# A change to a kernel

A Trainium2 kernel in Tile for eight cores. Each change is traced through the code before it is run; then its result is given, and at the end why.

## The inputs

From the reference program:

~~~python
kernel_name = 'mk_conv_preact_d2_conv_nchw512_53fb84'
~~~

The reference program's inputs, by name, type and shape, before any split over the cores:

~~~text
x: bfloat16 [8, 512, 64, 64]
L0_conv_w_q: bfloat16 [512, 512]
L0_conv_w_off1: bfloat16 [64]
L0_conv_b_off1: bfloat16 [64]
L0_conv_w_off2: bfloat16 [2, 64]
L0_conv_w_kv: bfloat16 [1024, 512]
L0_conv_w_out: bfloat16 [512, 512]
L0_conv_b_out: bfloat16 [512]
L1_conv_conv_w: bfloat16 [32, 512]
L1_conv_conv_b: bfloat16 [32]
L1_conv_dw_w: bfloat16 [32, 1, 3, 3]
L1_conv_dw_b: bfloat16 [32]
L1_conv_fc1_w: bfloat16 [256, 1024]
L1_conv_fc1_b: bfloat16 [256]
L1_conv_fc2_w: bfloat16 [1024, 256]
L1_conv_fc2_b: bfloat16 [1024]
L1_conv_de_w: bfloat16 [32, 1, 3, 3]
L1_conv_de_b: bfloat16 [32]
L1_conv_out_w: bfloat16 [512, 32]
L1_conv_out_b: bfloat16 [512]
~~~

## The kernel

This version passes the check below. Parts that the changes do not touch are left out, as marked.

~~~python
import contextlib
import numpy as np
from concourse import mybir, bass
from concourse.libnrt import (
    PhysicalAddress,
    get_dma_mask_from_physical,
    logical_to_physical_core_id,
)
BF = mybir.dt.bfloat16
F32 = mybir.dt.float32
U32 = mybir.dt.uint32
ACT = mybir.ActivationFunctionType
OP = mybir.AluOpType
AX = mybir.AxisListType
POOL = mybir.EngineType.Pool
NC_ = 8
GROUPS = [list(range(8))]
def input_shard_spec():
    return {}
def kernel(tc, ins, outs):
    nc = tc.nc
    out = outs[0]
    oc_view = out.rearrange("b c h w -> b c (h w)")
    ins = {n: h[:] for n, h in ins.items()}
    x = ins["x"]
    pid = nc.partition_id()
    tabs = [nc.dram_tensor(f"tab{m}", [8192, 64], BF) for m in range(4)]
# ... lines 28 to 33 left out
    for jt in range(2):
# ... lines 35 to 50 left out
    ):
        pa = stack.enter_context(tc.sbuf_pool(name="pa", bufs=1))
        wrk = pa
        nc.scalar.preload_act_table_set("natural_log_exp_and_others")
        def psS():
            return ps.tile([128, 1024], F32, name="S", tag="S")
        def psO():
            return ps.tile([128, 512], F32, name="O", tag="O")
        def psZ():
            return ps.tile([128, 512], F32, name="Z", tag="Z", bufs=1)
        def psW():
            return ps.tile([128, 512], F32, name="W", tag="W", bufs=1)
        ident_f = pa.tile([128, 128], F32, name="ident_f")
        nc.scalar.dma_start(out=ident_f[:], in_=ident_d[:])
        blk_f = cst.tile([128, 128], F32, name="blk_f")
        nc.scalar.dma_start(out=blk_f[:], in_=blk_d[:])
        xf = cst.tile([128, 4, 4096], BF, name="xf")
        xs = x[bass.ds(pid, 1)].rearrange("b (k p) h w -> p (b k) (h w)", p=128)
        wq_n = pa.tile([128, 4, 512], BF, name="wq_n")
        for k in range(4):
            for h in range(2):
                nc.sync.dma_start(out=xf[:, k, h * 2048 : h * 2048 + 2048], in_=xs[:, k, h * 2048 : h * 2048 + 2048])
            if k == 1:
                nc.sync.dma_start(out=wq_n[:], in_=ins["L0_conv_w_q"].rearrange("(t p) c -> p t c", p=128))
        woff1 = pa.tile([128, 1], F32, name="woff1")
        boff1 = pa.tile([128, 1], F32, name="boff1")
        w2b = pa.tile([128, 4], F32, name="w2b")
# ... lines 78 to 87 left out
        base_t = pa.tile([128, 32], F32, name="base_t")
        nc.sync.dma_start(out=base_t[:], in_=base_d[:])
        goff_t = pa.tile([128, 16], F32, name="goff_t")
        nc.sync.dma_start(out=goff_t[:], in_=goff_d[:])
        wkv_n = pa.tile([128, 8, 512], BF, name="wkv_n")
        nc.sync.dma_start(out=wkv_n[:], in_=ins["L0_conv_w_kv"].rearrange("(t p) c -> p t c", p=128))
        wo_n = pa.tile([128, 4, 512], BF, name="wo_n")
        nc.sync.dma_start(out=wo_n[:], in_=ins["L0_conv_w_out"].rearrange("(t p) c -> p t c", p=128))
        convw_n = pa.tile([32, 512], BF, name="convw_n")
        nc.sync.dma_start(out=convw_n[:], in_=ins["L1_conv_conv_w"])
        outw_n = pa.tile([128, 4, 32], BF, name="outw_n")
# ... lines 99 to 101 left out
        f1_n = pa.tile([128, 2, 160], BF, name="f1_n")
# ... lines 103 to 105 left out
        f2a_n = pa.tile([128, 256], BF, name="f2a_n")
        f2b_n = pa.tile([32, 256], BF, name="f2b_n")
        nc.sync.dma_start(out=f2a_n[:], in_=ins["L1_conv_fc2_w"][bass.ds(n0, 128), :])
        nc.sync.dma_start(out=f2b_n[:], in_=ins["L1_conv_fc2_w"][bass.ds(n1, 32), :])
        mask = cst.tile([128, 1], F32, name="mask")
        nc.sync.dma_start(out=mask[:], in_=msk_d[bass.ds(pid, 1), :].rearrange("o p -> p o"))
        f2brow = cst.tile([128, 160], BF, name="f2brow")
# ... lines 113 to 115 left out
        dwb = cst.tile([32, 1], F32, name="dwb")
        nc.gpsimd.dma_start(out=dwb[:], in_=ins["L1_conv_dw_b"].unsqueeze(1))
        dww = pa.tile([128, 9], BF, name="dww")
# ... lines 119 to 122 left out
        dew = pa.tile([128, 9], BF, name="dew")
        outb = cst.tile([128, 4], F32, name="outb")
        bout = cst.tile([128, 4], F32, name="bout")
        f1b = cst.tile([128, 2], F32, name="f1b")
        convb = cst.tile([32, 1], F32, name="convb")
        deb = cst.tile([32, 1], BF, name="deb")
# ... lines 129 to 137 left out
        ident = cst.tile([128, 128], BF, name="ident")
        nc.vector.tensor_copy(ident[:], ident_f[:])
        blk2_f = cst.tile([128, 128], F32, name="blk2_f")
        nc.vector.tensor_scalar(blk2_f[:], blk_f[:], 1.0 / 4096.0, None, op0=OP.mult)
        ones = cst.tile([128, 64], BF, name="ones")
        nc.gpsimd.memset(ones[:], 1.0)
        wqT = pa.tile([128, 4, 512], BF, name="wqT")
        wkvT = pa.tile([128, 4, 1024], BF, name="wkvT")
        woT = cst.tile([128, 4, 512], BF, name="woT")
        flip = [0]
        def evac(dst, src):
            flip[0] ^= 1
            if flip[0]:
                nc.vector.tensor_copy(dst, src)
            else:
                nc.scalar.copy(dst, src)
        def transpose_weight(dst, src, nt):
            for t0 in range(0, nt, 4):
                for k in range(4):
                    pt = ps.tile([128, 1024], BF, name="TO", tag="O")
                    for t in range(4):
                        nc.tensor.transpose(
                            pt[:, t * 128 : t * 128 + 128], src[:, t0 + t, k * 128 : k * 128 + 128], ident[:]
                        )
                    evac(dst[:, k, t0 * 128 : t0 * 128 + 512], pt[:, 0:512])
        transpose_weight(wqT, wq_n, 4)
        NB = 5
        st_b = pa.tile([128, 4, NB, 6], F32, name="st_b")
        mv = cst.tile([128, 4, 2], F32, name="mv")
        sa = cst.tile([128, 4], F32, name="sa")
        sq = cst.tile([128, 4], F32, name="sq")
        ND = NB * 512
        for k in range(4):
            for s in range(NB):
                nc.vector.bn_stats(st_b[:, k, s, :], xf[:, k, s * 512 : s * 512 + 512])
            junk = pa.tile([128, 4096 - ND], BF, name="junk", bufs=1)
            nc.scalar.activation(junk[:], xf[:, k, ND:], ACT.Copy, accum_out=sa[:, k : k + 1])
            junk2 = pa.tile([128, 4096 - ND], BF, name="junk2", tag="junk", bufs=1)
            nc.scalar.activation(junk2[:], xf[:, k, ND:], ACT.Square, accum_out=sq[:, k : k + 1])
            nc.vector.bn_aggr(mv[:, k, :], st_b[:, k].rearrange("p s d -> p (s d)"))
        me = cst.tile([128, 2, 4], F32, name="me")
        tmp4 = cst.tile([128, 4], F32, name="tmp4")
# ... lines 180 to 186 left out
        def group_norm(me_ap, ab, eps, wrk):
            pg = psW()
            nc.tensor.matmul(pg[:, 0:8], lhsT=blk_f[:], rhs=me_ap, start=True, stop=True)
            gs = wrk.tile([128, 2, 4], F32, name="gs")
            nc.vector.tensor_copy(gs[:].rearrange("p a b -> p (a b)"), pg[:, 0:8])
            t1 = wrk.tile([128, 4], F32, name="t1")
            nc.vector.tensor_tensor(t1[:], gs[:, 0, :], gs[:, 0, :], op=OP.mult)
            nc.vector.scalar_tensor_tensor(t1[:], gs[:, 1, :], eps, t1[:], op0=OP.add, op1=OP.subtract)
            nc.scalar.activation(t1[:], t1[:], ACT.Ln)
            nc.scalar.activation(ab[:, 0, :], t1[:], ACT.Exp, scale=-0.5)
            nc.vector.scalar_tensor_tensor(ab[:, 1, :], gs[:, 0, :], -1.0, ab[:, 0, :], op0=OP.mult, op1=OP.mult)
            return pg
        ab1 = cst.tile([128, 2, 4], F32, name="ab1")
        group_norm(me[:].rearrange("p a b -> p (a b)"), ab1, 1e-5, pa)
        for k in range(4):
            if k == 1:
                nc.scalar.activation(
                    xf[:, k, :], xf[:, k, :], ACT.Identity, bias=ab1[:, 1, k : k + 1], scale=ab1[:, 0, k : k + 1]
                )
            else:
                nc.vector.tensor_scalar(
                    xf[:, k, :], xf[:, k, :], ab1[:, 0, k : k + 1], ab1[:, 1, k : k + 1], op0=OP.mult, op1=OP.add
                )
        transpose_weight(wkvT, wkv_n, 8)
        transpose_weight(woT, wo_n, 4)
        cwT = cst.tile([128, 4, 32], BF, name="cwT")
        pt = ps.tile([128, 512], BF, name="T", tag="W", bufs=1)
        for k in range(4):
            nc.tensor.transpose(pt[:, k * 32 : k * 32 + 32], convw_n[:, k * 128 : k * 128 + 128], ident[0:32, 0:32])
        nc.vector.tensor_copy(cwT[:].rearrange("p a b -> p (a b)"), pt[:, 0:128])
        ow_rep = pa.tile([128, 4, 4, 32], BF, name="ow_rep")
        nc.vector.tensor_copy(ow_rep[:], outw_n[:].unsqueeze(2).broadcast_to([128, 4, 4, 32]))
        pt = ps.tile([128, 512], BF, name="T", tag="W", bufs=1)
        for t in range(4):
            nc.tensor.transpose(pt[:, t * 128 : t * 128 + 128], ow_rep[:, t].rearrange("p s c -> p (s c)"), ident[:])
        ow4 = pa.tile([128, 512], BF, name="ow4")
        nc.vector.tensor_copy(ow4[:], pt[:])
        pb = psW()
        for t in range(4):
            nc.tensor.matmul(
                pb[:, t : t + 1], lhsT=ow4[0:32, t * 128 : t * 128 + 128], rhs=deb[:], start=True, stop=True
            )
        cb = cst.tile([128, 4], F32, name="cb")
        nc.vector.tensor_tensor(cb[:], pb[:, 0:4], outb[:], op=OP.add)
        tap = pa.tile([128, 4], F32, name="tap")
# ... lines 232 to 244 left out
        owp = cst.tile([128, 4, 512], BF, name="owp")
        for ph in range(4):
            nc.vector.tensor_scalar(owp[:, ph, :], ow4[:], tap[:, ph : ph + 1], None, op0=OP.mult)
        f1a = cst.tile([128, 256], BF, name="f1a")
        f1e = cst.tile([32, 256], BF, name="f1e")
        pt = ps.tile([128, 512], BF, name="T", tag="W", bufs=1)
        for t in range(2):
            nc.tensor.transpose(pt[:, t * 128 : t * 128 + 128], f1_n[:, t, 0:128], ident[:])
            nc.tensor.transpose(pt[0:32, 256 + t * 128 : 256 + t * 128 + 128], f1_n[:, t, 128:160], ident[:])
        nc.vector.tensor_copy(f1a[:], pt[:, 0:256])
        nc.vector.tensor_scalar(f1e[:], pt[0:32, 256:512], mask[0:32, :], None, op0=OP.mult)
        f2T = cst.tile([128, 2, 160], BF, name="f2T")
        pt = ps.tile([128, 512], BF, name="T", tag="W", bufs=1)
        for t in range(2):
            nc.tensor.transpose(pt[:, t * 160 : t * 160 + 128], f2a_n[:, t * 128 : t * 128 + 128], ident[:])
            nc.tensor.transpose(
                pt[:, t * 160 + 128 : t * 160 + 160], f2b_n[:, t * 128 : t * 128 + 128], ident[0:32, 0:32]
            )
        ptv = pt[:, 0:320].rearrange("p (t n) -> p t n", t=2)
        nc.vector.tensor_copy(f2T[:, :, 0:128], ptv[:, :, 0:128])
        nc.vector.tensor_scalar(f2T[:, :, 128:160], ptv[:, :, 128:160], mask[:], None, op0=OP.mult)
        nc.vector.tensor_scalar(f2brow[:, 128:160], f2brow[:, 128:160], mask[:], None, op0=OP.mult)
        diag = cst.tile([128, 9, 32], BF, name="diag")
# ... lines 268 to 274 left out
        cws = [cst.tile([128, 4, 64], BF, name=f"cws{i}") for i in range(2)]
        for i in range(2):
            nc.gpsimd.memset(cws[i][:], 0.0)
        ybz = cst.tile([128, 1], F32, name="ybz")
        nc.gpsimd.memset(ybz[:], 0.0)
        ypad = [cst.tile([128, 10, 66], BF, name=f"ypad{i}") for i in range(2)]
        ystk = [cst.tile([128, 4, 32], BF, name=f"ystk{i}") for i in range(2)]
# ... lines 282 to 284 left out
        kvT = pa.tile([128, 2, 512], BF, name="kvT")
        kvf = pa.tile([128, 4, 256], BF, name="kvf")
        qcs = [cst.tile([128, 8, 512], BF, name=f"qc{m}") for m in range(4)]
        qts, gats = {}, {}
        def q_table(m, tbs):
            if 0 in tbs:
                qts[m] = pa.tile([128, 32, 128], BF, name="qt", bufs=4)
            qt = qts[m]
            tv = tabs[m][:].rearrange("(p t g) c -> p (t g c)", p=128, g=2)
            for tb in tbs:
                pS = psS()
                for t in range(8):
                    tt = tb * 8 + t
                    for k in range(4):
                        nc.tensor.matmul(
                            pS[:, t * 128 : t * 128 + 128],
                            lhsT=xf[:, k, tt::32],
                            rhs=wqT[:, k, m * 128 : m * 128 + 128],
                            start=(k == 0),
                            stop=(k == 3),
                        )
                nc.scalar.copy(qt[:, tb * 8 : tb * 8 + 8, :].rearrange("p t c -> p (t c)"), pS[:])
                if tb % 2:
                    lo = (tb - 1) * 1024
                    nc.sync.dma_start(
                        out=tv[:, lo : lo + 2048], in_=qt[:].rearrange("p t c -> p (t c)")[:, lo : lo + 2048]
                    )
        def q_gather(m):
            gat = pa.tile([128, 2, 2, 2, 3, 64], BF, name="gat", bufs=2)
            for jt in range(2):
                for g in range(2):
                    for r in range(2):
                        q = ((jt * 4 + m) * 2 + g) * 2 + r
                        nc.gpsimd.indirect_dma_start(
                            gat[:, jt, g, r].rearrange("p a c -> p (a c)"),
                            None,
                            tabs[m][:],
                            bass.IndirectOffsetOnAxis(ap=idx[:, q : q + 1], axis=0),
                        )
            gats[m] = gat
        def q_sum(m):
            gat = gats[m]
            for jt in range(2):
                q0 = (jt * 4 + m) * 2
                wv = wc[:, q0 : q0 + 2].rearrange("p g r c -> p (g r) c").unsqueeze(3).broadcast_to([128, 4, 2, 64])
                pr = pa.tile([128, 2, 4, 64], BF, name="pr", bufs=2)
                nc.vector.tensor_tensor(
                    pr[:].rearrange("p g (r a) c -> p (g r) a c", a=2),
                    gat[:, jt, :, :, 0:3:2, :].rearrange("p g r a c -> p (g r) a c"),
                    wv,
                    op=OP.mult,
                )
                h2 = pa.tile([128, 2, 2, 64], BF, name="h2", bufs=2)
                nc.vector.tensor_tensor(h2[:], pr[:, :, 0:2, :], pr[:, :, 2:4, :], op=OP.add)
                nc.vector.tensor_tensor(
                    kvT[:, jt, m * 128 : m * 128 + 128].rearrange("p (g c) -> p g c", g=2),
                    h2[:, :, 0, :],
                    h2[:, :, 1, :],
                    op=OP.add,
                )
        def q_feats(m):
            pt = ps.tile([128, 512], BF, name="T", tag="W", bufs=1)
            for jt in range(2):
                nc.tensor.transpose(
                    pt[:, jt * 128 : jt * 128 + 128], kvT[:, jt, m * 128 : m * 128 + 128], ident[:]
                )
            nc.vector.tensor_copy(kvf[:, m, :], pt[:, 0:256])
        def q_exchange(m, cc):
            qs = pa.tile([128, 8, 512], BF, name="qs", bufs=2)
            qv = qs[:].rearrange("c r (p t) -> c t (r p)", t=32)
            for tb in range(4):
                pt = ps.tile([128, 1024], BF, name="TO", tag="O")
                for t in range(8):
                    nc.tensor.transpose(pt[:, t * 128 : t * 128 + 128], qts[m][:, tb * 8 + t, :], ident[:])
                cp = nc.vector.tensor_copy if tb % 2 else nc.scalar.copy
                cp(qv[:, tb * 8 : tb * 8 + 8, :], pt[:].rearrange("c (t p) -> c t p", t=8))
            cc.remote_dma_broadcast_einops(qcs[m][:], qs[:], remote_sem=cc.sems[m], rearrange="R P S F -> S P R F")
            cc.wait_inc(cc.sems[m], 16, acquire=[qcs[m][:]])
        kv_mine = cst.tile([128, 4, 512], BF, name="kv_mine")
        pkv = {}
        def kv_part(m):
            if m == 0:
                pkv["k"], pkv["v"] = psS(), psS()
            pk, pv = pkv["k"], pkv["v"]
            for jt in range(2):
                nc.tensor.matmul(
                    pv[:, jt * 512 : jt * 512 + 512],
                    lhsT=kvf[:, m, jt * 128 : jt * 128 + 128],
                    rhs=wkvT[:, m, 512:1024],
                    start=(m == 0),
                    stop=(m == 3),
                )
            if m == 3:
                for ot in range(4):
                    for k in range(4):
                        nc.tensor.matmul(
                            pk[:, ot * 256 : ot * 256 + 256],
                            lhsT=wkvT[:, k, ot * 128 : ot * 128 + 128],
                            rhs=kvf[:, k, :],
                            start=(k == 0),
                            stop=(k == 3),
                        )
        def kv_store():
            pk, pv = pkv["k"], pkv["v"]
            nc.vector.tensor_scalar(
                kv_mine[:, :, 0:256], pk[:].rearrange("p (m j) -> p m j", m=4), 0.125, None, op0=OP.mult
            )
            nc.scalar.copy(
                kv_mine[:, :, 256:512].rearrange("p m (t c) -> p t m c", t=2),
                pv[:].rearrange("p (t m c) -> p t m c", t=2, m=4),
            )
        with tc.collective(replica_groups=GROUPS, shared_outs=[t[:] for t in qcs], sems=4) as cc:
            with tc.manual_schedule():
                xds = xf[:].rearrange("p k (h w) -> p k h w", w=64)
                tg = pa.tile([128, 4, 256], F32, name="tg")
                for m2 in range(2):
                    pq = psO()
                    for mm in range(2):
                        m = m2 * 2 + mm
                        for k in range(4):
                            nc.tensor.matmul(
                                pq[:, mm * 256 : mm * 256 + 256],
                                lhsT=wqT[:, k, m * 128 : m * 128 + 128],
                                rhs=xds[:, k, ::4, ::4],
                                start=(k == 0),
                                stop=(k == 3),
                            )
                    nc.scalar.activation(
                        tg[:, 2 * m2 : 2 * m2 + 2, :].rearrange("p a b -> p (a b)"), pq[:], ACT.Gelu, bias=boff1[:], scale=woff1[:]
                    )
                q_table(0, [0])
                po = psW()
                for jt in range(2):
                    for m in range(4):
                        c0 = (jt * 4 + m) * 4
                        nc.tensor.matmul(
                            po[:, c0 : c0 + 4], lhsT=tg[:, m, jt * 128 : jt * 128 + 128], rhs=w2b[:], start=True, stop=True
                        )
                off = pa.tile([128, 32], F32, name="off")
                th = nc.scalar.activation(off[:], po[:, 0:32], ACT.Tanh)
                pl = nc.scalar.preload_act_table_set("natural_log_exp_and_others")
                tc.add_manual_dep(
                    pl.ins,
                    th.ins.name,
                    mybir.DependencyInfo(mybir.DependencyClass.Sync, mybir.DependencyReason.DATA),
                    reason="table set for the attention phase",
                )
                pp = pa.tile([128, 32], F32, name="pp")
                nc.vector.scalar_tensor_tensor(pp[:], off[:], 4.0 * 64.0 / 15.0, base_t[:], op0=OP.mult, op1=OP.add)
                fl = pa.tile([128, 32], F32, name="fl")
                nc.vector.tensor_scalar(fl[:], pp[:], -0.5, 0.0, op0=OP.add, op1=OP.max)
                nc.vector.tensor_scalar(fl[:], fl[:], 62.0, 8388608.0, op0=OP.min, op1=OP.add)
                nc.vector.tensor_scalar(fl[:], fl[:], -8388608.0, None, op0=OP.add)
                flv = fl[:].rearrange("p (q d) -> p q d", d=2)
                idf = pa.tile([128, 16, 2], F32, name="idf")
                nc.vector.scalar_tensor_tensor(idf[:, :, 0], flv[:, :, 0], 64.0, flv[:, :, 1], op0=OP.mult, op1=OP.add)
                nc.vector.scalar_tensor_tensor(idf[:, :, 0], idf[:, :, 0], 2.0, goff_t[:], op0=OP.mult, op1=OP.add)
                nc.vector.tensor_scalar(idf[:, :, 1], idf[:, :, 0], 128.0, None, op0=OP.add)
                idx = pa.tile([128, 32], U32, name="idx")
                nc.vector.tensor_copy(idx[:], idf[:].rearrange("p a b -> p (a b)"))
                wt = pa.tile([128, 2, 32], F32, name="wt")
                nc.vector.tensor_tensor(wt[:, 0, :], fl[:], pp[:], op=OP.subtract)
                nc.vector.tensor_scalar(wt[:, 1, :], wt[:, 0, :], 1.0, None, op0=OP.add)
                wneg = pa.tile([128, 2, 32], F32, name="wneg")
                nc.vector.tensor_scalar(wneg[:], wt[:], -1.0, None, op0=OP.mult)
                nc.vector.tensor_tensor(wt[:], wt[:], wneg[:], op=OP.max)
                nc.vector.tensor_scalar(wt[:], wt[:], -1.0, 1.0, op0=OP.mult, op1=OP.add)
                nc.vector.tensor_scalar(wt[:], wt[:], 0.0, None, op0=OP.max)
                wtv = wt[:].rearrange("p n (q d) -> p n q d", d=2)
                wc = pa.tile([128, 16, 2, 2], BF, name="wc")
                for r in range(2):
                    for c in range(2):
                        nc.vector.tensor_tensor(wc[:, :, r, c], wtv[:, r, :, 0], wtv[:, c, :, 1], op=OP.mult)
                q_table(0, [1, 2, 3])
                q_gather(0)
                q_table(1, [0, 1, 2, 3])
                q_gather(1)
                q_table(2, [0, 1, 2, 3])
                q_gather(2)
                q_table(3, [0, 1])
                q_sum(0)
                q_feats(0)
                q_table(3, [2, 3])
                q_gather(3)
                q_exchange(0, cc)
                q_sum(1)
                q_feats(1)
                q_exchange(1, cc)
                q_exchange(2, cc)
                q_sum(2)
                q_feats(2)
                kv_part(0)
                kv_part(1)
                q_exchange(3, cc)
                kv_part(2)
                q_sum(3)
                q_feats(3)
                kv_part(3)
                kv_store()
        xkv = xf[:].rearrange("p m (b n) -> p m b n", n=512)
        with tc.collective(replica_groups=GROUPS, shared_outs=[xf[:]], sems=4) as cc:
            for m in range(4):
                cc.remote_dma_broadcast_einops(
                    xkv[:, m], kv_mine[:, m, :], remote_sem=cc.sems[m], repeat="R p f -> S p R f"
                )
                cc.wait_inc(cc.sems[m], 16, acquire=[xkv[:, m]])
        stack.close()
        wrk = stack.enter_context(tc.sbuf_pool(name="pb", bufs=2, reuse_waits="tile"))
        x2s, sts, y1s, atts, Ps, SS, heads = {}, {}, {}, {}, {}, {}, {}
        NST = 7
        stg = [wrk.tile([128, 7, 512], BF, name=f"stg{i}", bufs=1) for i in range(NST)]
        yas = [wrk.tile([128, 8, 64], F32, name=f"ya{i}", bufs=1) for i in range(2)]
        salls = [wrk.tile([128, 8, 8], F32, name=f"sall{i}", bufs=1) for i in range(8)]
        def S(b, m):
            P = wrk.tile([128, 2, 2, 512], BF, name="P", tag="P", bufs=3)
# ... lines 500 to 511 left out
        def Z(b, m):
            P = Ps[b, m]
# ... lines 514 to 523 left out
            lz = wrk.tile([128, 512], F32, name="lz", bufs=1)
            nc.scalar.activation(lz[:], pZ[:], ACT.Ln)
            rz = wrk.tile([128, 512], F32, name="rz")
            nc.scalar.activation(rz[:], lz[:], ACT.Exp, scale=-1.0)
            Ps[b, m] = (P, rz)
        def O(b, m):
            P, rz = Ps.pop((b, m))
            if m == 0:
                atts[b] = wrk.tile([128, 4, 512], BF, name="att", bufs=1)
# ... lines 533 to 544 left out
        def X(b):
            xc = wrk.tile([128, 4, 512], BF, name="xc", bufs=5)
            nc.sync.dma_start(
                out=xc[:], in_=x[b].rearrange("(k p) h w -> p k (h w)", p=128)[:, :, bass.ds(pid * 512, 512)]
            )
            x2s[b] = xc
        def W(b, ots):
            x2 = x2s[b]
            att = atts[b]
            if 0 in ots:
                sts[b] = wrk.tile([128, 2, 4], F32, name="st")
# ... lines 556 to 575 left out
        def Wsq(b):
            st, x2 = sts[b], x2s[b]
            for ot in range(4):
                jk = wrk.tile([128, 512], BF, name="jk")
# ... lines 580 to 591 left out
        def Wsend(b):
            st = sts[b]
            sa_ = salls[b]
            cc.remote_dma_broadcast_einops(
                sa_[:], st[:].rearrange("p a b -> p (a b)"), remote_sem=cc.sems[b], repeat="R p f -> S p R f"
            )
            done = 4 * (b - 2) + 1
            if done > 0:
                for d in copied[done - 1]:
                    after(cc.last_trigger, d, "slots free")
            cc.wait_inc(cc.sems[b], 16, acquire=[sa_[:]])
            sts[b] = sa_
        def H1a(b):
            me2 = wrk.tile([128, 8], F32, name="me2")
            nc.vector.tensor_reduce(out=me2[:], in_=sts[b][:].rearrange("p r f -> p f r"), op=OP.add, axis=AX.X)
            heads[b] = me2
        def H1b(b):
            me2 = heads[b]
            pg = psW()
            nc.tensor.matmul(pg[:, 0:8], lhsT=blk2_f[:], rhs=me2[:], start=True, stop=True)
            gs = wrk.tile([128, 2, 4], F32, name="gs")
            nc.vector.tensor_copy(gs[:].rearrange("p a b -> p (a b)"), pg[:, 0:8])
            t1 = wrk.tile([128, 4], F32, name="t1")
            nc.vector.tensor_tensor(t1[:], gs[:, 0, :], gs[:, 0, :], op=OP.mult)
            nc.vector.scalar_tensor_tensor(t1[:], gs[:, 1, :], 1e-5, t1[:], op0=OP.add, op1=OP.subtract)
            heads[b] = pg, gs, t1
        def H1c(b):
            pg, gs, t1 = heads[b]
            ab = wrk.tile([128, 2, 4], F32, name="ab2")
            nc.scalar.activation(t1[:], t1[:], ACT.Ln)
            nc.scalar.activation(ab[:, 0, :], t1[:], ACT.Exp, scale=-0.5)
            nm = wrk.tile([128, 4], BF, name="nm")
            nc.vector.scalar_tensor_tensor(nm[:], gs[:, 0, :], -1.0, ab[:, 0, :], op0=OP.mult, op1=OP.mult)
            cw = cws[b % 2]
            nc.vector.tensor_tensor(cw[:, :, 0:32], cwT[:], ab[:, 0, :].unsqueeze(2).broadcast_to([128, 4, 32]), op=OP.mult)
            heads[b] = cw, nm, pg
# ... lines 628 to 643 left out
        def H3(b):
# ... lines 645 to 657 left out
            ydc = wrk.tile([32, 160], BF, name="ydc")
# ... lines 659 to 661 left out
        def H4(b):
            ydc = heads[b]
            pt = ps.tile([128, 512], BF, name="T", tag="W", bufs=1)
            nc.tensor.transpose(pt[:, 0:32], ydc[:, 0:128], ident[0:32, 0:32])
            nc.tensor.transpose(pt[0:32, 32:64], ydc[:, 128:160], ident[0:32, 0:32])
            yd = wrk.tile([128, 2, 32], BF, name="yd")
            nc.vector.tensor_copy(yd[:, 0, :], pt[:, 0:32])
            nc.vector.tensor_copy(yd[0:32, 1, :], pt[0:32, 32:64])
            heads[b] = yd
        def H5(b):
# ... lines 672 to 688 left out
            y1 = wrk.tile([128, 64], F32, name="y1")
# ... lines 690 to 697 left out
        def T2a(b):
            ysum = wrk.tile([128, 64], F32, name="ysum")
            nc.vector.tensor_reduce(out=ysum[:], in_=y1s[b][:].rearrange("p r f -> p f r"), op=OP.add, axis=AX.X)
            yr = wrk.tile([128, 2, 4, 32], BF, name="yr")
# ... lines 702 to 731 left out
        def after(later, earlier, why):
            tc.add_manual_dep(
                later.ins,
                earlier.ins.name,
                mybir.DependencyInfo(mybir.DependencyClass.Sync, mybir.DependencyReason.DATA),
                reason=why,
            )
        copied = []
        def T3(b, ot):
            yk = ystk[b % 2]
            fo = wrk.tile([128, 512], BF, name="fo", bufs=4)
# ... lines 743 to 785 left out
        def run(f, b, *a):
            if 0 <= b < 8:
                f(b, *a)
        bufs = [t[:] for t in salls + yas + stg]
# ... lines 790 to 832 left out
~~~

## The check

Each version is built for the chip and then run in the instruction-level simulator with its race detector on. The run must end, and the outputs must be finite and agree with the reference within bounds. A version can fail by a data race, a semaphore race, a deadlock, NaN or inf, wrong values, a read of memory that it has not written, or a refusal by the build. The simulator fills memory that was never written with NaN and refuses most reads of bytes that still belong to an earlier tile. Tile gives a tile its slot at its first write; tiles of one tag take their slots in the order in which the code first writes them, while other ready work may be reordered; a deadlock over slots is found when the kernel is built. The race detector takes semaphore waits and drains, with what follows from them, as order. Queue order serves between TensorE's matmuls and transposes, except in the row-tile case below; on another engine it does not order a compute instruction's write after an earlier compute instruction's read, whatever the distance. It also counts as data races, when nothing orders them, two engines on one PSUM bank and 32-partition quadrant, reads included; two matmuls from different row tiles of one tiling mode into one bank and quadrant; and two Pool instructions in which different Q7 cores both read or both write the same 16 partitions, the cores being counted from each operand's start partition. A wait on an engine's compute instruction covers its earlier compute instructions. Most reads of SBUF or PSUM bytes last written under another tensor's name are refused, padding included.

## Change 1, to the kernel above

~~~diff
--- before.py
+++ after.py
@@ -70,8 +70,7 @@
         for k in range(4):
             for h in range(2):
                 nc.sync.dma_start(out=xf[:, k, h * 2048 : h * 2048 + 2048], in_=xs[:, k, h * 2048 : h * 2048 + 2048])
-            if k == 1:
-                nc.sync.dma_start(out=wq_n[:], in_=ins["L0_conv_w_q"].rearrange("(t p) c -> p t c", p=128))
+        nc.sync.dma_start(out=wq_n[:], in_=ins["L0_conv_w_q"].rearrange("(t p) c -> p t c", p=128))
         woff1 = pa.tile([128, 1], F32, name="woff1")
         boff1 = pa.tile([128, 1], F32, name="boff1")
         w2b = pa.tile([128, 4], F32, name="w2b")
@@ -151,16 +150,15 @@
                 nc.vector.tensor_copy(dst, src)
             else:
                 nc.scalar.copy(dst, src)
-        def transpose_weight(dst, src, nt):
-            for t0 in range(0, nt, 4):
-                for k in range(4):
-                    pt = ps.tile([128, 1024], BF, name="TO", tag="O")
-                    for t in range(4):
-                        nc.tensor.transpose(
-                            pt[:, t * 128 : t * 128 + 128], src[:, t0 + t, k * 128 : k * 128 + 128], ident[:]
-                        )
-                    evac(dst[:, k, t0 * 128 : t0 * 128 + 512], pt[:, 0:512])
-        transpose_weight(wqT, wq_n, 4)
+        def transpose_weight(dst, src, t0):
+            for k in range(4):
+                pt = ps.tile([128, 1024], BF, name="TO", tag="O")
+                for t in range(4):
+                    nc.tensor.transpose(
+                        pt[:, t * 128 : t * 128 + 128], src[:, t0 + t, k * 128 : k * 128 + 128], ident[:]
+                    )
+                evac(dst[:, k, t0 * 128 : t0 * 128 + 512], pt[:, 0:512])
+        transpose_weight(wqT, wq_n, 0)
         NB = 5
         st_b = pa.tile([128, 4, NB, 6], F32, name="st_b")
         mv = cst.tile([128, 4, 2], F32, name="mv")
@@ -198,36 +196,12 @@
             return pg
         ab1 = cst.tile([128, 2, 4], F32, name="ab1")
         group_norm(me[:].rearrange("p a b -> p (a b)"), ab1, 1e-5, pa)
-        for k in range(4):
-            if k == 1:
-                nc.scalar.activation(
-                    xf[:, k, :], xf[:, k, :], ACT.Identity, bias=ab1[:, 1, k : k + 1], scale=ab1[:, 0, k : k + 1]
-                )
-            else:
-                nc.vector.tensor_scalar(
-                    xf[:, k, :], xf[:, k, :], ab1[:, 0, k : k + 1], ab1[:, 1, k : k + 1], op0=OP.mult, op1=OP.add
-                )
-        transpose_weight(wkvT, wkv_n, 8)
-        transpose_weight(woT, wo_n, 4)
         cwT = cst.tile([128, 4, 32], BF, name="cwT")
-        pt = ps.tile([128, 512], BF, name="T", tag="W", bufs=1)
-        for k in range(4):
-            nc.tensor.transpose(pt[:, k * 32 : k * 32 + 32], convw_n[:, k * 128 : k * 128 + 128], ident[0:32, 0:32])
-        nc.vector.tensor_copy(cwT[:].rearrange("p a b -> p (a b)"), pt[:, 0:128])
-        ow_rep = pa.tile([128, 4, 4, 32], BF, name="ow_rep")
-        nc.vector.tensor_copy(ow_rep[:], outw_n[:].unsqueeze(2).broadcast_to([128, 4, 4, 32]))
-        pt = ps.tile([128, 512], BF, name="T", tag="W", bufs=1)
-        for t in range(4):
-            nc.tensor.transpose(pt[:, t * 128 : t * 128 + 128], ow_rep[:, t].rearrange("p s c -> p (s c)"), ident[:])
-        ow4 = pa.tile([128, 512], BF, name="ow4")
-        nc.vector.tensor_copy(ow4[:], pt[:])
-        pb = psW()
-        for t in range(4):
-            nc.tensor.matmul(
-                pb[:, t : t + 1], lhsT=ow4[0:32, t * 128 : t * 128 + 128], rhs=deb[:], start=True, stop=True
-            )
         cb = cst.tile([128, 4], F32, name="cb")
-        nc.vector.tensor_tensor(cb[:], pb[:, 0:4], outb[:], op=OP.add)
+        owp = cst.tile([128, 4, 512], BF, name="owp")
+        f1a = cst.tile([128, 256], BF, name="f1a")
+        f1e = cst.tile([32, 256], BF, name="f1e")
+        f2T = cst.tile([128, 2, 160], BF, name="f2T")
         tap = pa.tile([128, 4], F32, name="tap")
         nc.gpsimd.memset(tap[:], 0.0)
         ktab = {(0, 0): 1, (1, 0): 2, (1, 1): 0}
@@ -242,28 +216,6 @@
                                 tap[32 * s : 32 * s + 32, py * 2 + px : py * 2 + px + 1],
                                 dew[32 * s : 32 * s + 32, ti : ti + 1],
                             )
-        owp = cst.tile([128, 4, 512], BF, name="owp")
-        for ph in range(4):
-            nc.vector.tensor_scalar(owp[:, ph, :], ow4[:], tap[:, ph : ph + 1], None, op0=OP.mult)
-        f1a = cst.tile([128, 256], BF, name="f1a")
-        f1e = cst.tile([32, 256], BF, name="f1e")
-        pt = ps.tile([128, 512], BF, name="T", tag="W", bufs=1)
-        for t in range(2):
-            nc.tensor.transpose(pt[:, t * 128 : t * 128 + 128], f1_n[:, t, 0:128], ident[:])
-            nc.tensor.transpose(pt[0:32, 256 + t * 128 : 256 + t * 128 + 128], f1_n[:, t, 128:160], ident[:])
-        nc.vector.tensor_copy(f1a[:], pt[:, 0:256])
-        nc.vector.tensor_scalar(f1e[:], pt[0:32, 256:512], mask[0:32, :], None, op0=OP.mult)
-        f2T = cst.tile([128, 2, 160], BF, name="f2T")
-        pt = ps.tile([128, 512], BF, name="T", tag="W", bufs=1)
-        for t in range(2):
-            nc.tensor.transpose(pt[:, t * 160 : t * 160 + 128], f2a_n[:, t * 128 : t * 128 + 128], ident[:])
-            nc.tensor.transpose(
-                pt[:, t * 160 + 128 : t * 160 + 160], f2b_n[:, t * 128 : t * 128 + 128], ident[0:32, 0:32]
-            )
-        ptv = pt[:, 0:320].rearrange("p (t n) -> p t n", t=2)
-        nc.vector.tensor_copy(f2T[:, :, 0:128], ptv[:, :, 0:128])
-        nc.vector.tensor_scalar(f2T[:, :, 128:160], ptv[:, :, 128:160], mask[:], None, op0=OP.mult)
-        nc.vector.tensor_scalar(f2brow[:, 128:160], f2brow[:, 128:160], mask[:], None, op0=OP.mult)
         diag = cst.tile([128, 9, 32], BF, name="diag")
         nc.gpsimd.memset(diag[:], 0.0)
         for s in range(2):
@@ -282,6 +234,42 @@
         for i in range(2):
             nc.gpsimd.memset(ypad[i][:], 0.0)
             nc.gpsimd.memset(ystk[i][:], 0.0)
+        def prep_rest():
+            pt = ps.tile([128, 512], BF, name="T", tag="W", bufs=1)
+            for k in range(4):
+                nc.tensor.transpose(pt[:, k * 32 : k * 32 + 32], convw_n[:, k * 128 : k * 128 + 128], ident[0:32, 0:32])
+            nc.vector.tensor_copy(cwT[:].rearrange("p a b -> p (a b)"), pt[:, 0:128])
+            ow_rep = pa.tile([128, 4, 4, 32], BF, name="ow_rep")
+            nc.vector.tensor_copy(ow_rep[:], outw_n[:].unsqueeze(2).broadcast_to([128, 4, 4, 32]))
+            pt = ps.tile([128, 512], BF, name="T", tag="W", bufs=1)
+            for t in range(4):
+                nc.tensor.transpose(pt[:, t * 128 : t * 128 + 128], ow_rep[:, t].rearrange("p s c -> p (s c)"), ident[:])
+            ow4 = pa.tile([128, 512], BF, name="ow4")
+            nc.vector.tensor_copy(ow4[:], pt[:])
+            pb = psW()
+            for t in range(4):
+                nc.tensor.matmul(
+                    pb[:, t : t + 1], lhsT=ow4[0:32, t * 128 : t * 128 + 128], rhs=deb[:], start=True, stop=True
+                )
+            nc.vector.tensor_tensor(cb[:], pb[:, 0:4], outb[:], op=OP.add)
+            for ph in range(4):
+                nc.vector.tensor_scalar(owp[:, ph, :], ow4[:], tap[:, ph : ph + 1], None, op0=OP.mult)
+            pt = ps.tile([128, 512], BF, name="T", tag="W", bufs=1)
+            for t in range(2):
+                nc.tensor.transpose(pt[:, t * 128 : t * 128 + 128], f1_n[:, t, 0:128], ident[:])
+                nc.tensor.transpose(pt[0:32, 256 + t * 128 : 256 + t * 128 + 128], f1_n[:, t, 128:160], ident[:])
+            nc.vector.tensor_copy(f1a[:], pt[:, 0:256])
+            nc.vector.tensor_scalar(f1e[:], pt[0:32, 256:512], mask[0:32, :], None, op0=OP.mult)
+            pt = ps.tile([128, 512], BF, name="T", tag="W", bufs=1)
+            for t in range(2):
+                nc.tensor.transpose(pt[:, t * 160 : t * 160 + 128], f2a_n[:, t * 128 : t * 128 + 128], ident[:])
+                nc.tensor.transpose(
+                    pt[:, t * 160 + 128 : t * 160 + 160], f2b_n[:, t * 128 : t * 128 + 128], ident[0:32, 0:32]
+                )
+            ptv = pt[:, 0:320].rearrange("p (t n) -> p t n", t=2)
+            nc.vector.tensor_copy(f2T[:, :, 0:128], ptv[:, :, 0:128])
+            nc.vector.tensor_scalar(f2T[:, :, 128:160], ptv[:, :, 128:160], mask[:], None, op0=OP.mult)
+            nc.vector.tensor_scalar(f2brow[:, 128:160], f2brow[:, 128:160], mask[:], None, op0=OP.mult)
         kvT = pa.tile([128, 2, 512], BF, name="kvT")
         kvf = pa.tile([128, 4, 256], BF, name="kvf")
         qcs = [cst.tile([128, 8, 512], BF, name=f"qc{m}") for m in range(4)]
@@ -310,7 +298,7 @@
                         out=tv[:, lo : lo + 2048], in_=qt[:].rearrange("p t c -> p (t c)")[:, lo : lo + 2048]
                     )
         def q_gather(m):
-            gat = pa.tile([128, 2, 2, 2, 3, 64], BF, name="gat", bufs=2)
+            gat = pa.tile([128, 2, 2, 2, 3, 64], BF, name="gat", bufs=4)
             for jt in range(2):
                 for g in range(2):
                     for r in range(2):
@@ -359,13 +347,16 @@
                 cp = nc.vector.tensor_copy if tb % 2 else nc.scalar.copy
                 cp(qv[:, tb * 8 : tb * 8 + 8, :], pt[:].rearrange("c (t p) -> c t p", t=8))
             cc.remote_dma_broadcast_einops(qcs[m][:], qs[:], remote_sem=cc.sems[m], rearrange="R P S F -> S P R F")
-            cc.wait_inc(cc.sems[m], 16, acquire=[qcs[m][:]])
         kv_mine = cst.tile([128, 4, 512], BF, name="kv_mine")
+        kpart = pa.tile([128, 1024], F32, name="kpart")
         pkv = {}
         def kv_part(m):
             if m == 0:
-                pkv["k"], pkv["v"] = psS(), psS()
-            pk, pv = pkv["k"], pkv["v"]
+                pkv["v"] = psS()
+            pv = pkv["v"]
+            if m == 2 or m == 3:
+                pk = psS()
+                ks = (0, 1, 2) if m == 2 else (3,)
             for jt in range(2):
                 nc.tensor.matmul(
                     pv[:, jt * 512 : jt * 512 + 512],
@@ -375,119 +366,158 @@
                     stop=(m == 3),
                 )
             if m == 3:
-                for ot in range(4):
+                nc.scalar.copy(
+                    kv_mine[:, :, 256:512].rearrange("p m (t c) -> p t m c", t=2),
+                    pv[:].rearrange("p (t m c) -> p t m c", t=2, m=4),
+                )
+            if m < 2:
+                return
+            for ot in range(4):
+                for k in ks:
+                    nc.tensor.matmul(
+                        pk[:, ot * 256 : ot * 256 + 256],
+                        lhsT=wkvT[:, k, ot * 128 : ot * 128 + 128],
+                        rhs=kvf[:, k, :],
+                        start=(k == ks[0]),
+                        stop=(k == ks[-1]),
+                    )
+            if m == 2:
+                nc.vector.tensor_scalar(kpart[:], pk[:], 0.125, None, op0=OP.mult)
+            else:
+                nc.vector.scalar_tensor_tensor(
+                    kv_mine[:, :, 0:256],
+                    pk[:].rearrange("p (m j) -> p m j", m=4),
+                    0.125,
+                    kpart[:].rearrange("p (m j) -> p m j", m=4),
+                    op0=OP.mult,
+                    op1=OP.add,
+                )
+        xkv = xf[:].rearrange("p m (b n) -> p m b n", n=512)
+        xds = xf[:].rearrange("p k (h w) -> p k h w", w=64)
+        xd = pa.tile([128, 4, 256], BF, name="xd")
+        seen = pa.tile([1, 4, 8], BF, name="seen")
+        tg = pa.tile([128, 4, 256], F32, name="tg")
+        with (
+            tc.collective(replica_groups=GROUPS, shared_outs=[t[:] for t in qcs] + [xf[:]], sems=8) as cc,
+            tc.manual_schedule(),
+        ):
+            for k in range(4):
+                xdk = xd[:, k, :].rearrange("p (h w) -> p h w", w=16)
+                if k % 2:
+                    nc.scalar.activation(
+                        xdk, xds[:, k, ::4, ::4], ACT.Identity, bias=ab1[:, 1, k : k + 1], scale=ab1[:, 0, k : k + 1]
+                    )
+                else:
+                    nc.vector.tensor_scalar(
+                        xdk, xds[:, k, ::4, ::4], ab1[:, 0, k : k + 1], ab1[:, 1, k : k + 1], op0=OP.mult, op1=OP.add
+                    )
+            for k in range(4):
+                if k == 1:
+                    nc.scalar.activation(
+                        xf[:, k, :], xf[:, k, :], ACT.Identity, bias=ab1[:, 1, k : k + 1], scale=ab1[:, 0, k : k + 1]
+                    )
+                else:
+                    nc.vector.tensor_scalar(
+                        xf[:, k, :], xf[:, k, :], ab1[:, 0, k : k + 1], ab1[:, 1, k : k + 1], op0=OP.mult, op1=OP.add
+                    )
+            for m2 in range(2):
+                pq = psO()
+                for mm in range(2):
+                    m = m2 * 2 + mm
                     for k in range(4):
                         nc.tensor.matmul(
-                            pk[:, ot * 256 : ot * 256 + 256],
-                            lhsT=wkvT[:, k, ot * 128 : ot * 128 + 128],
-                            rhs=kvf[:, k, :],
+                            pq[:, mm * 256 : mm * 256 + 256],
+                            lhsT=wqT[:, k, m * 128 : m * 128 + 128],
+                            rhs=xd[:, k, :],
                             start=(k == 0),
                             stop=(k == 3),
                         )
-        def kv_store():
-            pk, pv = pkv["k"], pkv["v"]
-            nc.vector.tensor_scalar(
-                kv_mine[:, :, 0:256], pk[:].rearrange("p (m j) -> p m j", m=4), 0.125, None, op0=OP.mult
+                nc.scalar.activation(
+                    tg[:, 2 * m2 : 2 * m2 + 2, :].rearrange("p a b -> p (a b)"),
+                    pq[:],
+                    ACT.Gelu,
+                    bias=boff1[:],
+                    scale=woff1[:],
+                )
+            po = psW()
+            for jt in range(2):
+                for m in range(4):
+                    c0 = (jt * 4 + m) * 4
+                    nc.tensor.matmul(
+                        po[:, c0 : c0 + 4], lhsT=tg[:, m, jt * 128 : jt * 128 + 128], rhs=w2b[:], start=True, stop=True
+                    )
+            off = pa.tile([128, 32], F32, name="off")
+            th = nc.scalar.activation(off[:], po[:, 0:32], ACT.Tanh)
+            pl = nc.scalar.preload_act_table_set("natural_log_exp_and_others")
+            tc.add_manual_dep(
+                pl.ins,
+                th.ins.name,
+                mybir.DependencyInfo(mybir.DependencyClass.Sync, mybir.DependencyReason.DATA),
+                reason="table set for the attention phase",
             )
-            nc.scalar.copy(
-                kv_mine[:, :, 256:512].rearrange("p m (t c) -> p t m c", t=2),
-                pv[:].rearrange("p (t m c) -> p t m c", t=2, m=4),
-            )
-        with tc.collective(replica_groups=GROUPS, shared_outs=[t[:] for t in qcs], sems=4) as cc:
-            with tc.manual_schedule():
-                xds = xf[:].rearrange("p k (h w) -> p k h w", w=64)
-                tg = pa.tile([128, 4, 256], F32, name="tg")
-                for m2 in range(2):
-                    pq = psO()
-                    for mm in range(2):
-                        m = m2 * 2 + mm
-                        for k in range(4):
-                            nc.tensor.matmul(
-                                pq[:, mm * 256 : mm * 256 + 256],
-                                lhsT=wqT[:, k, m * 128 : m * 128 + 128],
-                                rhs=xds[:, k, ::4, ::4],
-                                start=(k == 0),
-                                stop=(k == 3),
-                            )
-                    nc.scalar.activation(
-                        tg[:, 2 * m2 : 2 * m2 + 2, :].rearrange("p a b -> p (a b)"), pq[:], ACT.Gelu, bias=boff1[:], scale=woff1[:]
-                    )
-                q_table(0, [0])
-                po = psW()
-                for jt in range(2):
-                    for m in range(4):
-                        c0 = (jt * 4 + m) * 4
-                        nc.tensor.matmul(
-                            po[:, c0 : c0 + 4], lhsT=tg[:, m, jt * 128 : jt * 128 + 128], rhs=w2b[:], start=True, stop=True
-                        )
-                off = pa.tile([128, 32], F32, name="off")
-                th = nc.scalar.activation(off[:], po[:, 0:32], ACT.Tanh)
-                pl = nc.scalar.preload_act_table_set("natural_log_exp_and_others")
-                tc.add_manual_dep(
-                    pl.ins,
-                    th.ins.name,
-                    mybir.DependencyInfo(mybir.DependencyClass.Sync, mybir.DependencyReason.DATA),
-                    reason="table set for the attention phase",
-                )
-                pp = pa.tile([128, 32], F32, name="pp")
-                nc.vector.scalar_tensor_tensor(pp[:], off[:], 4.0 * 64.0 / 15.0, base_t[:], op0=OP.mult, op1=OP.add)
-                fl = pa.tile([128, 32], F32, name="fl")
-                nc.vector.tensor_scalar(fl[:], pp[:], -0.5, 0.0, op0=OP.add, op1=OP.max)
-                nc.vector.tensor_scalar(fl[:], fl[:], 62.0, 8388608.0, op0=OP.min, op1=OP.add)
-                nc.vector.tensor_scalar(fl[:], fl[:], -8388608.0, None, op0=OP.add)
-                flv = fl[:].rearrange("p (q d) -> p q d", d=2)
-                idf = pa.tile([128, 16, 2], F32, name="idf")
-                nc.vector.scalar_tensor_tensor(idf[:, :, 0], flv[:, :, 0], 64.0, flv[:, :, 1], op0=OP.mult, op1=OP.add)
-                nc.vector.scalar_tensor_tensor(idf[:, :, 0], idf[:, :, 0], 2.0, goff_t[:], op0=OP.mult, op1=OP.add)
-                nc.vector.tensor_scalar(idf[:, :, 1], idf[:, :, 0], 128.0, None, op0=OP.add)
-                idx = pa.tile([128, 32], U32, name="idx")
-                nc.vector.tensor_copy(idx[:], idf[:].rearrange("p a b -> p (a b)"))
-                wt = pa.tile([128, 2, 32], F32, name="wt")
-                nc.vector.tensor_tensor(wt[:, 0, :], fl[:], pp[:], op=OP.subtract)
-                nc.vector.tensor_scalar(wt[:, 1, :], wt[:, 0, :], 1.0, None, op0=OP.add)
-                wneg = pa.tile([128, 2, 32], F32, name="wneg")
-                nc.vector.tensor_scalar(wneg[:], wt[:], -1.0, None, op0=OP.mult)
-                nc.vector.tensor_tensor(wt[:], wt[:], wneg[:], op=OP.max)
-                nc.vector.tensor_scalar(wt[:], wt[:], -1.0, 1.0, op0=OP.mult, op1=OP.add)
-                nc.vector.tensor_scalar(wt[:], wt[:], 0.0, None, op0=OP.max)
-                wtv = wt[:].rearrange("p n (q d) -> p n q d", d=2)
-                wc = pa.tile([128, 16, 2, 2], BF, name="wc")
-                for r in range(2):
-                    for c in range(2):
-                        nc.vector.tensor_tensor(wc[:, :, r, c], wtv[:, r, :, 0], wtv[:, c, :, 1], op=OP.mult)
-                q_table(0, [1, 2, 3])
-                q_gather(0)
-                q_table(1, [0, 1, 2, 3])
-                q_gather(1)
-                q_table(2, [0, 1, 2, 3])
-                q_gather(2)
-                q_table(3, [0, 1])
-                q_sum(0)
-                q_feats(0)
-                q_table(3, [2, 3])
-                q_gather(3)
-                q_exchange(0, cc)
-                q_sum(1)
-                q_feats(1)
-                q_exchange(1, cc)
-                q_exchange(2, cc)
-                q_sum(2)
-                q_feats(2)
-                kv_part(0)
-                kv_part(1)
-                q_exchange(3, cc)
-                kv_part(2)
-                q_sum(3)
-                q_feats(3)
-                kv_part(3)
-                kv_store()
-        xkv = xf[:].rearrange("p m (b n) -> p m b n", n=512)
-        with tc.collective(replica_groups=GROUPS, shared_outs=[xf[:]], sems=4) as cc:
+            pp = pa.tile([128, 32], F32, name="pp")
+            nc.vector.scalar_tensor_tensor(pp[:], off[:], 4.0 * 64.0 / 15.0, base_t[:], op0=OP.mult, op1=OP.add)
+            fl = pa.tile([128, 32], F32, name="fl")
+            nc.vector.tensor_scalar(fl[:], pp[:], -0.5, 0.0, op0=OP.add, op1=OP.max)
+            nc.vector.tensor_scalar(fl[:], fl[:], 62.0, 8388608.0, op0=OP.min, op1=OP.add)
+            nc.vector.tensor_scalar(fl[:], fl[:], -8388608.0, None, op0=OP.add)
+            flv = fl[:].rearrange("p (q d) -> p q d", d=2)
+            idf = pa.tile([128, 16, 2], F32, name="idf")
+            nc.vector.scalar_tensor_tensor(idf[:, :, 0], flv[:, :, 0], 64.0, flv[:, :, 1], op0=OP.mult, op1=OP.add)
+            nc.vector.scalar_tensor_tensor(idf[:, :, 0], idf[:, :, 0], 2.0, goff_t[:], op0=OP.mult, op1=OP.add)
+            nc.vector.tensor_scalar(idf[:, :, 1], idf[:, :, 0], 128.0, None, op0=OP.add)
+            idx = pa.tile([128, 32], U32, name="idx")
+            nc.vector.tensor_copy(idx[:], idf[:].rearrange("p a b -> p (a b)"))
+            q_table(0, [0, 1, 2, 3])
+            q_gather(0)
+            wt = pa.tile([128, 2, 32], F32, name="wt")
+            nc.vector.tensor_tensor(wt[:, 0, :], fl[:], pp[:], op=OP.subtract)
+            nc.vector.tensor_scalar(wt[:, 1, :], wt[:, 0, :], 1.0, None, op0=OP.add)
+            wneg = pa.tile([128, 2, 32], F32, name="wneg")
+            nc.vector.tensor_scalar(wneg[:], wt[:], -1.0, None, op0=OP.mult)
+            nc.vector.tensor_tensor(wt[:], wt[:], wneg[:], op=OP.max)
+            nc.vector.tensor_scalar(wt[:], wt[:], -1.0, 1.0, op0=OP.mult, op1=OP.add)
+            nc.vector.tensor_scalar(wt[:], wt[:], 0.0, None, op0=OP.max)
+            wtv = wt[:].rearrange("p n (q d) -> p n q d", d=2)
+            wc = pa.tile([128, 16, 2, 2], BF, name="wc")
+            for r in range(2):
+                for c in range(2):
+                    nc.vector.tensor_tensor(wc[:, :, r, c], wtv[:, r, :, 0], wtv[:, c, :, 1], op=OP.mult)
+            q_table(1, [0, 1, 2, 3])
+            q_gather(1)
+            q_table(2, [0, 1, 2, 3])
+            q_gather(2)
+            q_sum(0)
+            q_table(3, [0, 1, 2, 3])
+            q_gather(3)
+            q_sum(1)
+            q_feats(0)
+            q_exchange(0, cc)
+            q_feats(1)
+            transpose_weight(wkvT, wkv_n, 0)
+            q_exchange(1, cc)
+            transpose_weight(wkvT, wkv_n, 4)
+            q_sum(2)
+            q_exchange(2, cc)
+            q_feats(2)
+            kv_part(0)
+            kv_part(1)
+            kv_part(2)
+            q_exchange(3, cc)
+            q_sum(3)
+            q_feats(3)
+            kv_part(3)
+            for m in range(4):
+                cc.wait_inc(cc.sems[m], 16, acquire=[qcs[m][:]])
+                nc.gpsimd.tensor_copy(seen[:, m, :], qcs[m][0:1, :, 0])
             for m in range(4):
                 cc.remote_dma_broadcast_einops(
-                    xkv[:, m], kv_mine[:, m, :], remote_sem=cc.sems[m], repeat="R p f -> S p R f"
-                )
-                cc.wait_inc(cc.sems[m], 16, acquire=[xkv[:, m]])
+                    xkv[:, m], kv_mine[:, m, :], remote_sem=cc.sems[4 + m], repeat="R p f -> S p R f"
+                )
+            for m in range(4):
+                cc.wait_inc(cc.sems[4 + m], 16, acquire=[xkv[:, m]])
+            transpose_weight(woT, wo_n, 0)
+            prep_rest()
         stack.close()
         wrk = stack.enter_context(tc.sbuf_pool(name="pb", bufs=2, reuse_waits="tile"))
         x2s, sts, y1s, atts, Ps, SS, heads = {}, {}, {}, {}, {}, {}, {}
~~~

### Trace

1. Hunks in order.
- `wq_n` is loaded after all eight `xf` pieces.
- `transpose_weight(dst, src, t0)` handles one group of four blocks (PSUM tag O).
- Normalisation of `xf`, the `wkvT`/`woT` transposes and the W-tag preparation leave their place. `owp`, `f1a`, `f1e`, `f2T` are only declared there. The preparation becomes `prep_rest()`.
- `gat` gets four buffers.
- `q_exchange` loses its `wait_inc`.
- `kv_part` keeps `pv` for m 0 to 3, forms `pk` twice, and adds `kpart`. `kv_store` goes.
- `xd` and `seen` are new.
- One collective with `shared_outs=[qcs..., xf]`, `sems=8` replaces two. The waits on sems 0 to 3 come late, then four Pool copies, four sends on sems 4 to 7, four waits, then `woT` and `prep_rest`.

2. Load and transposes. `transpose_weight(wqT, wq_n, 0)` still follows the DMA into `wq_n` as its reader. Calls with t0 = 0 and 4 for `wkvT` write columns 0:512 and 512:1024 for k = 0..3, reading `src[:, 0..3]` and `src[:, 4..7]`. That is the former loop for nt = 8. Both calls precede `kv_part(0)`, whose `rhs=wkvT[:, m, 512:1024]` needs the second.

3. Does `prep_rest` miss an input or deliver too late? `tap` is filled before the definition; `deb`, `outb`, `mask`, `f1_n`, `f2a_n`, `f2b_n` come earlier. Its W tiles come one after another: T to `cwT`, T to `ow4`, `pb` to `cb`, T to `f1a`/`f1e`, T to `f2T`. Each is read by Vector before the next first write, so a single slot suffices. It runs before `stack.close()`, so the `pa` sources still exist, and the consumers lie in the next phase.

4. Space. Growth is `gat` 2 × 3072 = 6144, `kpart` 4096, `xd` 2048 and `seen` 64 bytes, about 12 KiB. Large persistent tiles are `xf` 32768, `qcs` 32768, `kv_mine`, `woT`, `owp` 4096 each. With the small ones, `cst` is near 87000. In `pa`: `qt` 32768, `qs` 16384, `gat` 12288, weights in and transposed 28672, `tg` 4096, `kpart` 4096, `junk` 3072 and the rest come near 119000. Together this is about 206000 against about 208 KiB. The left-out declarations prevent a full total, but the gap is larger than 5 KiB. No overflow follows.

5. `xd`. Even k run on Vector, odd on Scalar, both reading `xds[:, k, ::4, ::4]` of the unnormalised `xf` with `ab1`. Then `xf[:, k, :]` is overwritten. For k = 3 Scalar reads and Vector overwrites; the tracked write-after-read puts a semaphore there. For k = 0 both are on Vector, and the dependency is tracked likewise. `xd[:, k, :]` is 16 × 16 = 256 columns, the same affine values as the former strided read of normalised `xf`. The values agree.

6. PSUM in `kv_part`. S tiles are two banks each; O, Z and W leave two S slots. m = 0: `pv` takes a slot, with `start=(m == 0)` in a separate bank for each jt. m = 1 adds. m = 2: `pk` takes the other, `ks=(0, 1, 2)`. ot 0 and 1 share a bank, but ot 0 is complete before ot 1's start clears bits, and bits are not data, as the Trainium skill's PSUM page states. Vector writes `kpart = 0.125*pk`. m = 3: a new `pk` waits for that read, already issued in the code, so there is no slot cycle. `ks=(3,)` has start and stop both true. The final operation has one PSUM input, `pk`, and one SBUF input, `kpart`, and gives 0.125·(sum over 0..2) + 0.125·(term 3). All of `kv_mine` is written: columns 0:256 by Vector, 256:512 by Scalar from the finished `pv`.

7. Features before use: order is sum 0, sum 1, feats 0, feats 1, sum 2, feats 2, parts 0, 1, 2, then sum 3, feats 3, part 3. `kv_part(2)` reads `kvf` 0 to 2, all present. `wc` is built before `q_sum(0)` and `idx` before `q_gather(0)`. The four `gat` tiles each have a slot, so `q_gather(3)` need not wait for a sum.

8. Fixed order of queues: could an engine block another for ever? `q_exchange(2)` reuses the `qs` slot of exchange 0 and needs that send's source reads finished. Those need peers' readiness for `qcs` and `xf`; local accesses before the collective are the statistics and earlier reads, which wait for no peer. Peers run the same sequence. No cycle appears.

9. The central question: can a peer's write into `xf` meet a local read? The second collective, which gave a fresh readiness for `xf`, is gone. Core B last reads `xf` in the matmuls of `q_table(3)`. Their results pass through `nc.scalar.copy(qt[...], pS[:])`, the transposes of `qts[3]`, the copies into `qs`, and B's send on sems[3]. Core A executes `cc.wait_inc(cc.sems[3], 16, acquire=[qcs[3][:]])`. As in the passing protocol, 16 is the total of all eight senders, so no partial count meets it. Hence A has B's send, which follows B's last `xf` read. Normalisation and `xd` precede those matmuls.

10. Does the wait hold A's later sends? Their source is `kv_mine`, which does not depend on `qcs`. The link is `nc.gpsimd.tensor_copy(seen[:, m, :], qcs[m][0:1, :, 0])`, which must wait for the acquired `qcs[m]`. Under `manual_schedule` the sends stand after it. If the send is issued on Pool, its sequencer passes the copies' waits first, so the trigger follows the arrivals. The printed code does not name the trigger's engine, a residual risk. No copy completion is required, only the passed semaphore wait.

11. The four Pool copies are SBUF to SBUF, one partition, [1, 8] to [1, 8], all served by core 0 and in disjoint slices. The Trainium skill's GPSIMD page warns about a different core's earlier write; no such access exists here. `qcs` row 0 is written in full by the remote sends.

12. Semaphores: sends 4 to 7 use `cc.sems[4 + m]`, each with one wait of 16 and one send per core. None is shared with an exchange. Later reads of `xf` through `xkv` follow `acquire=[xkv[:, m]]`, covering all four m. `woT` and `prep_rest` do not touch `xf`.

13. Weighing: no certain fault was found. The riskiest new access is the remote write into `xkv` while `xf` was locally in use inside the same collective. It is closed by the late `wait_inc` on `cc.sems[m]` together with the `seen` copy. What remains is the trigger's engine, the builder's treatment of local writes to a shared output, and the space margin. The forecast is that the version passes.

Verdict before the run: it passes the check (chance of passing: 75 in 100).

### Result

The version passed the check.

## Why change 1 passed

A near version failed with a data race:

~~~text
concourse.bass_interp.WorkerRaceCondition: Worker process crashed during simulation: 1 (exit code 1), 2 (exit code 1), 4 (exit code 1), 6 (exit code 1), 7 (exit code 1), 8 (exit code 1)
Worker 1 raised bass_rust.RaceCondition: Multi-core race on xf_120: prior op issued by core 0, current op issued by core 3 (detected on core 0)
WRITE(xf_120) without proper synchronization with prior op READ(xf_120) which is core 0 DVE instruction #39, but this WRITE is only synchronized with core 0 DVE instructions through #25.
[cut]
~~~

From that version to this one:

~~~diff
--- before.py
+++ after.py
@@ -396,4 +396,5 @@
         xds = xf[:].rearrange("p k (h w) -> p k h w", w=64)
         xd = pa.tile([128, 4, 256], BF, name="xd")
+        seen = pa.tile([1, 4, 8], BF, name="seen")
         tg = pa.tile([128, 4, 256], F32, name="tg")
         with (
@@ -509,4 +510,5 @@
             for m in range(4):
                 cc.wait_inc(cc.sems[m], 16, acquire=[qcs[m][:]])
+                nc.gpsimd.tensor_copy(seen[:, m, :], qcs[m][0:1, :, 0])
             for m in range(4):
                 cc.remote_dma_broadcast_einops(
~~~

The easiest place to break is the push into `xkv`, a view of `xf`, inside the collective in which each core still reads `xf`. In the earlier kernel a second collective with `shared_outs=[xf[:]]` opened after those reads, and its readiness covered them. Now one collective lists `xf`, and the normalisation, the `xd` reads and the `q_table` matmuls come after it opens.

The deciding rule, from the tools' settled facts: `cc.wait_inc` executes nothing by default. This core's later accesses of the `acquire=` buffers wait for the count. `kv_mine` is not such a buffer, so the late waits alone leave the sends free.

The line that holds is `nc.gpsimd.tensor_copy(seen[:, m, :], qcs[m][0:1, :, 0])`. It reads an acquired buffer, so Pool waits for 16 on `cc.sems[m]`, two from each of eight senders, and the sends come behind it. A peer's contribution to `cc.sems[3]` follows its `q_table(3)` matmuls, hence its last `xf` reads.

The near version lacks only the `seen` lines. Its message shows core 3 writing `xf_120`, ordered with core 0's DVE only through #25, while DVE #39 reads it. The read is likely one from the `xd` or normalisation loops. That the #25 bound is the opening readiness is likely too.

On a chip. No chip run of this version is shown, and a pass in the simulator leaves that open.

The trace in hindsight. The forecast was right. Step 10 decided it: the Pool copy of `qcs[m]` carries the wait that the later sends stand behind.

Step 9 is false in "Core A executes `cc.wait_inc(cc.sems[3], 16, acquire=[qcs[3][:]])`": by default it executes nothing, and the wait sits on the first read of `qcs[3]`, the `seen` copy. The near version kept the same late `wait_inc` calls and raced.

The trigger's engine, open in step 10, was a guess; the pass and the near race show that the Pool copies order the sends. The space estimate of step 4 and the slot count of step 6 rested partly on left-out declarations; the build accepts both.

To carry over. When two collectives are merged and a later push overwrites a buffer still read locally inside the merged one, check that something holds the push on Pool, such as an executed Pool instruction that reads an acquired buffer ahead of it, and that the awaited peer sends follow the peers' last reads; a default `cc.wait_inc` alone does not hold a push that touches no acquired buffer.
